# A change to a kernel

A Trainium2 kernel in raw Bass. Each change is traced through the code before it is run; then its result is given, and at the end why.

## The inputs

The reference program's inputs, by name, type and shape:

~~~text
L0_attn_x: float32 [2, 1024, 128]
L0_attn_W_attn: float32 [128, 384]
L0_attn_b_attn: float32 [384]
L0_attn_W_proj: float32 [128, 128]
L0_attn_b_proj: float32 [128]
L0_ffn_Wqkv: float32 [6, 128, 3072]
L0_ffn_q_scale: float32 [6, 64]
L0_ffn_k_scale: float32 [6, 64]
L0_ffn_Wo: float32 [6, 1024, 128]
L0_ffn_ln_g: float32 [6, 128]
L0_ffn_ln_b: float32 [6, 128]
L0_ffn_W1: float32 [6, 128, 682]
L0_ffn_b1: float32 [6, 682]
L0_ffn_W2: float32 [6, 341, 128]
L0_ffn_b2: float32 [6, 128]
~~~

## The kernel

This version passes the check below. Parts that the changes do not touch are left out, as marked.

~~~python
import concourse.bass as bass
from concourse import mybir
from contextlib import ExitStack
B, N, C, P = 2, 1024, 128, 128
TILES = B * N // P
PER_SEQ = N // P
DEPTH, HEADS, WIN = 6, 16, 32
D = 64
DA = C // HEADS
INNER = HEADS * D
FF = int(C * 4 * 2 / 3)
KEYS = WIN + P
HALF = P // 2
SPAN = HALF + WIN
FF_CHUNKS = [(0, 128), (128, 128), (256, FF - 256)]
CHUNKS = HEADS // 2
ROWS = 32
PER_ROW = ROWS // DA
SUPER = 4
SUPERS = TILES // SUPER
HB = 8 * D
PAR = 9
EPS = 1e-5
QK_AT, V_AT = [0, 1, 2, 4], [3, 5]
COLUMN = [0, INNER, HB, 2 * INNER, INNER + HB, 2 * INNER + HB]
def build(nc, x, Wa, ba, Wp, bp, Wqkv, Wo, scales, W1, W2, par, rope, ident, identb, mask, select, out):
    f32, f32r, bf16 = mybir.dt.float32, mybir.dt.float32r, mybir.dt.bfloat16
    ALU, ACT, AX = mybir.AluOpType, mybir.ActivationFunctionType, mybir.AxisListType
    ctx = ExitStack()
    with ctx:
        def sb(name, shape, dt=f32):
            return ctx.enter_context(nc.sbuf_tensor(name, shape, dt))
        def sem(name):
            return ctx.enter_context(nc.semaphore(name))
        x_nat = sb("x_nat", [P, TILES, C])
        nat2 = sb("nat2", [P, 2, TILES, C])
        y_nat, ln_nat = nat2[:, 0], nat2[:, 1]
        xA = sb("xA", [C, TILES + 1, P + 1])
        xB = sb("xB", [C, TILES + 1, P + 1])
        w_hi = sb("w_hi", [C, 3 * INNER], f32r)
        w_lo = sb("w_lo", [C, 3 * INNER], f32r)
        wo = sb("wo", [P, CHUNKS, C])
        w1 = sb("w1", [C, 2 * FF])
        w2 = sb("w2", [P, 3, C])
        vec = sb("vec", [P, PAR])
        scl = sb("scl", [P, 4, D])
        rope0 = sb("rope0", [P, 4, PER_SEQ, D])
        ropeL = sb("ropeL", [P, 4, TILES, D])
        idf = sb("idf", [P, P])
        idb = sb("idb", [P, P], mybir.dt.uint16)
        sel = sb("sel", [P, PER_ROW])
        bias_c = sb("bias_c", [P, 3])
        bias_q = sb("bias_q", [P, 1])
        msk = sb("msk", [P, TILES, SPAN], mybir.dt.uint16)
        vspace = sb("vspace", [P, 4 * INNER])
        vw = vspace[0:SPAN, :].rearrange("p (r h c) -> p r h c", r=2, h=2)
        at = [0]
        def first_only(columns):
            at[0] += columns
            return vspace[:, at[0] - columns:at[0]]
        wa = first_only(3 * C)
        bias_p = first_only(C)
        wp = first_only(C)
        xs0 = first_only(2 * P).rearrange("p (r q) -> p r q", r=2)
        vw1 = first_only(4 * C)[0:SPAN, :].rearrange("p (r h c) -> p r h c", r=2, h=2)
        prob1 = first_only(8 * SPAN).rearrange("p (h k) -> p h k", h=8)
        pT1 = first_only(8 * P)[0:SPAN, :].rearrange("p (h q) -> p h q", h=8)
        flat2 = nat2[:, :, :, :].rearrange("p a t c -> p (a t c)")
        wqkv = flat2[:, 0:3 * INNER]
        sq = flat2[:, 3 * INNER:3 * INNER + 2 * HB].rearrange("p (r c) -> p r c", r=2)
        shared = sb("shared", [P, 2 * HEADS * KEYS])
        wqkv0 = shared[:, 0:3 * INNER]
        kEach = shared[:, 3 * INNER:3 * INNER + 2 * PER_ROW * KEYS].rearrange("p (a h k) -> p a h k", a=2, h=PER_ROW)
        follows = sb("follows", [P, TILES])
        half_neg = sb("half_neg", [P, TILES])
        xs = sb("xs", [C, 2, P], f32r)
        xs_lo = sb("xs_lo", [C, 2, P], f32r)
        n2 = sb("n2", [P, 2, 8])
        n2c = sb("n2c", [P, 2, 8])
        rn = sb("rn", [P, 2, 8])
        tc_ = sb("tc_", [P, 2, HB])
        ts_ = sb("ts_", [P, 2, HB])
        tsum = sb("tsum", [P, 2, HB])
        w_nat = sb("w_nat", [P, 2, HB])
        qT = sb("qT", [P, 2, 8, P])
        kT = sb("kT", [P, 2, 8, KEYS])
        v_nat = sb("v_nat", [P, 2, INNER])
        nmax = sb("nmax", [P, 2, HEADS])
        prob = sb("prob", [P, 8, SPAN])
        lsum = sb("lsum", [P, 2, HEADS])
        linv = sb("linv", [P, 2, HEADS])
        pT = sb("pT", [SPAN, 8, P])
        o_nat = sb("o_nat", [P, 2, HB])
        oT = sb("oT", [P, 2, HB])
        used = 2 * 3 * SUPER * P
        xf = shared[:, used:used + 2 * SUPER * P].rearrange("p (a t q) -> p a t q", a=2, t=SUPER)
        used += 2 * SUPER * P
        xn = sb("xn", [P, SUPER, C])
        xnT = sb("xnT", [C, 2, SUPER * P])
        gl = shared[:, used:used + 2 * SUPER * P].rearrange("p (a q) -> p a q", a=2)
        hid = shared[:, 0:2 * 3 * SUPER * P].rearrange("p (a i q) -> p a i q", a=2, i=3)
        stats = sb("stats", [P, TILES, 6])
        mv = sb("mv", [P, TILES, 2])
        veps = sb("veps", [P, TILES])
        rstd = sb("rstd", [P, TILES])
        bank = [ctx.enter_context(nc.psum_tensor(f"bank{i}", [P, 512], f32)) for i in range(8)]
        PJ, SB, OB, YB = bank[0:2], bank[2:4], bank[5], bank[7]
        RING = {4: bank[4], 6: bank[6]}
        S1, QKV = (bank[2:4], bank[0:2]), bank[7]
        PROB1, PT1 = (prob[:, :, :], prob1), (pT[:, :, :], pT1)
        phase = sem("phase")
        x_in = [sem(f"x_in{s}") for s in range(SUPERS)]
        c_loaded = sem("c_loaded")
        scl_loaded, qkv_loaded, wo_loaded = sem("scl_loaded"), sem("qkv_loaded"), sem("wo_loaded")
        ffn_loaded = sem("ffn_loaded")
        edge = sem("edge")
        init_done = sem("init_done")
        rope_ready = sem("rope_ready")
        w_split, w_rest = sem("w_split"), sem("w_rest")
        n_eps, n_pow, n_norm, n_step = sem("n_eps"), sem("n_pow"), sem("n_norm"), sem("n_step")
        lnT_full, lnT_free = sem("lnT_full"), sem("lnT_free")
        a_bias, a_xs, a_pj = sem("a_bias"), sem("a_xs"), sem("a_pj")
        a_q, a_k, a_v, a_prev, a_keys = sem("a_q"), sem("a_k"), sem("a_v"), sem("a_prev"), sem("a_keys")
        a_s, a_max, a_p = sem("a_s"), sem("a_max"), sem("a_p")
        a_pt_full, a_pt_evac, a_pv = sem("a_pt_full"), sem("a_pt_evac"), sem("a_pv")
        a_seen, a_before = [sem("a_seen0"), sem("a_seen1")], [sem("a_before0"), sem("a_before1")]
        a_linv, a_o, a_ot_full, a_ot_evac = sem("a_linv"), sem("a_o"), sem("a_ot_full"), sem("a_ot_evac")
        a_wo, a_y = sem("a_wo"), sem("a_y")
        xs_ready, xs_rest = sem("xs_ready"), sem("xs_rest")
        pj_ready, pj_act, pj_dve = sem("pj_ready"), sem("pj_act"), sem("pj_dve")
        n2_ready, n2c_ready = sem("n2_ready"), sem("n2c_ready")
        pool_step, w_ready = sem("pool_step"), sem("w_ready")
        tp_full, tp_free, prev_ready = sem("tp_full"), sem("tp_free"), sem("prev_ready")
        s_ready, max_ready, p_ready = sem("s_ready"), sem("max_ready"), sem("p_ready")
        pt_full, pt_evac, pv_done = sem("pt_full"), sem("pt_evac"), sem("pv_done")
        v_seen = [sem("v_seen0"), sem("v_seen1")]
        v_prev = [sem("v_prev0"), sem("v_prev1")]
        linv_ready, o_evac = sem("linv_ready"), sem("o_evac")
        ot_full, ot_evac = sem("ot_full"), sem("ot_evac")
        wo_done, y_free = sem("wo_done"), sem("y_free")
        f_x, f_t1, f_st, f_eps, f_pow, f_xn, f_t2, f_xnT = (sem(n) for n in (
            "f_x", "f_t1", "f_st", "f_eps", "f_pow", "f_xn", "f_t2", "f_xnT"))
        f_gate, f_act, f_up, f_hid, f_down, f_out = (sem(n) for n in (
            "f_gate", "f_act", "f_up", "f_hid", "f_down", "f_out"))
        out_ready, out_stored = sem("out_ready"), sem("out_stored")
        CONSTS = 16 * 9
        def at_least(eng, s, value):
            if not (isinstance(value, int) and value <= 0):
                eng.wait_ge(s, value)
        def begin(eng, k):
            at_least(eng, phase, 4 * k)
        def end(eng):
            eng.drain().then_inc(phase, 1)
        T1, T2, GATE, UP, DOWN = bank[0:2], bank[6], (bank[2], bank[4]), (bank[3], bank[5]), bank[7]
        def tiles(eng, tile, close, base):
            tile(base, 0, 0, True, False)
            tile(base + 1, 1, 1, False, False)
            with eng.Fori(1, TILES // 2 - 1) as i:
                tile(base + i * 2, i * 2, 0, False, False)
                tile(base + i * 2 + 1, i * 2 + 1, 1, False, False)
            tile(base + TILES - 2, TILES - 2, 0, False, False)
            tile(base + TILES - 1, TILES - 1, 1, False, True)
            close(base + TILES - 1, TILES - 1, 1)
        def layers(eng, layer):
            layer(0, False)
            with eng.Fori(1, DEPTH - 1) as l:
                layer(l, False)
            layer(DEPTH - 1, True)
        def seen(t, p):
            return t * 16 + (32 if p == 0 else 16)
        def prev_in(t, p):
            return t * 8 + (0 if p == 0 else 8)
        block = ctx.enter_context(nc.Block())
        @block.sync
        def _(eng):
# ... lines 176 to 183 left out
            def move_first(t, p, last=False):
                eng.wait_ge(a_v, t + 1)
                at_least(eng, a_pv, t * 2 - 2)
                eng.dma_start(vw1[WIN:SPAN, p, 0, :], v_nat[0:HALF, p, 0:C]).then_inc(a_seen[p], 16)
                eng.dma_start(vw1[:, p, 1, :], v_nat[WIN:P, p, 0:C]).then_inc(a_seen[p], 16)
                if not last:
                    at_least(eng, a_pv, t * 2)
                    eng.dma_start(vw1[0:WIN, 1 - p, 0, :], v_nat[P - WIN:P, p, 0:C]).then_inc(a_before[1 - p], 16)
            def move_values(t, p, last=False):
                eng.wait_ge(pj_act, t * 6 + 6)
                at_least(eng, pv_done, t * 2 - 2)
                eng.dma_start(vw[WIN:SPAN, p, 0, :], v_nat[0:HALF, p, :]).then_inc(v_seen[p], 16)
                eng.dma_start(vw[:, p, 1, :], v_nat[WIN:P, p, :]).then_inc(v_seen[p], 16)
                if not last:
                    at_least(eng, pv_done, t * 2)
                    eng.dma_start(vw[0:WIN, 1 - p, 0, :], v_nat[P - WIN:P, p, :]).then_inc(v_prev[1 - p], 16)
            for l in range(DEPTH):
                t0 = l * TILES
                if l == 0:
                    eng.dma_start(scl[:, :, :], scales[l, :, :, :]).then_inc(scl_loaded, 16)
                    eng.dma_start(wqkv0, Wqkv[l, :, :]).then_inc(qkv_loaded, 16)
                    eng.dma_start(wo[:, :, :], Wo[l, :, :].rearrange("(i p) c -> p i c", p=P)).then_inc(wo_loaded, 16)
                    eng.dma_start(w1[:, :], W1[l, :, :]).then_inc(ffn_loaded, 16)
                    eng.dma_start(w2[:, :, :], W2[l, :, :].rearrange("(i p) c -> p i c", p=P)).then_inc(ffn_loaded, 16)
                    eng.dma_start(vec[:, :], par[l, :, :]).then_inc(ffn_loaded, 16)
                    move_first(0, 0)
                    move_first(1, 1)
                    with eng.Fori(1, TILES // 2 - 1) as i:
                        move_first(i * 2, 0)
                        move_first(i * 2 + 1, 1)
                    move_first(TILES - 2, 0)
                    move_first(TILES - 1, 1, True)
                    eng.wait_ge(phase, 4 * 3)
                move_values(t0, 0)
                if l < DEPTH - 1:
                    eng.wait_ge(rope_ready, 4 * (l + 1))
                    eng.dma_start(scl[:, :, :], scales[l + 1, :, :, :]).then_inc(scl_loaded, 16)
                    eng.wait_ge(w_rest, 3 * (l + 1))
                    eng.dma_start(wqkv, Wqkv[l + 1, :, :]).then_inc(qkv_loaded, 16)
                move_values(t0 + 1, 1)
                with eng.Fori(1, TILES // 2 - 1) as i:
                    move_values(i * 2 + t0, 0)
                    move_values(i * 2 + (t0 + 1), 1)
                move_values(t0 + TILES - 2, 0)
                move_values(t0 + TILES - 1, 1, l == DEPTH - 1)
                if l < DEPTH - 1:
                    eng.wait_ge(wo_done, 2 * TILES * (l + 1))
                    eng.dma_start(wo[:, :, :], Wo[l + 1, :, :].rearrange("(i p) c -> p i c", p=P)).then_inc(wo_loaded, 16)
                    eng.wait_ge(f_out, SUPERS * (l + 1))
                    eng.dma_start(w1[:, :], W1[l + 1, :, :]).then_inc(ffn_loaded, 16)
                    eng.dma_start(w2[:, :, :], W2[l + 1, :, :].rearrange("(i p) c -> p i c", p=P)).then_inc(ffn_loaded, 16)
                    eng.dma_start(vec[:, :], par[l + 1, :, :]).then_inc(ffn_loaded, 16)
            for s in range(SUPERS):
                eng.wait_ge(out_ready, s + 1)
                eng.dma_start(out[s * SUPER * P:(s + 1) * SUPER * P, :].rearrange("(t p) c -> p t c", p=P),
                              x_nat[:, s * SUPER:(s + 1) * SUPER, :]).then_inc(out_stored, 16)
            eng.wait_ge(out_stored, 16 * SUPERS)
        @block.gpsimd
        def _(eng):
            def pow_norm(k, g):
                eng.wait_ge(n_eps, k * SUPERS + g + 1)
                nc.gpsimd.tensor_tensor(rstd[:, g * SUPER:(g + 1) * SUPER], veps[:, g * SUPER:(g + 1) * SUPER],
                                        half_neg[:, 0:SUPER], ALU.pow).then_inc(n_pow, 1)
            nc.gpsimd.memset(half_neg[:, :], -0.5).then_inc(init_done, 1)
            nc.gpsimd.memset(follows[:, :], 1.0).then_inc(init_done, 1)
            nc.gpsimd.memset(vw1[0:WIN, 0, 0, :], 0.0).then_inc(init_done, 1)
            nc.gpsimd.memset(xA[:, :, :], 0.0).then_inc(init_done, 1)
            eng.wait_ge(init_done, 4)
            nc.gpsimd.memset(follows[:, 0:TILES:PER_SEQ], 0.0).then_inc(init_done, 1)
            pow_norm(0, 0)
            pow_norm(0, 1)
            nc.gpsimd.memset(kT[:, :, :, :], 0.0).then_inc(init_done, 1)
            pow_norm(0, 2)
            pow_norm(0, 3)
            nc.gpsimd.memset(xB[:, :, :], 0.0).then_inc(init_done, 1)
            nc.gpsimd.memset(w_nat[:, :, :], 0.0).then_inc(init_done, 1)
            eng.wait_ge(init_done, 8)
            def rotate(q_idx):
                for j in range(4):
                    r, Q = j % 2, q_idx + j
                    eng.wait_ge(n2c_ready, Q + 1)
                    nc.gpsimd.tensor_tensor(rn[:, r, :], n2c[:, r, :], half_neg[:, 0:8], ALU.pow).then_inc(pool_step, 1)
                    eng.wait_ge(pj_dve, Q + 1)
                    nc.gpsimd.tensor_tensor(tsum[:, r, :], tc_[:, r, :], ts_[:, r, :], ALU.add).then_inc(pool_step, 1)
                    eng.wait_ge(pool_step, Q * 2 + 2)
                    at_least(eng, tp_full, Q - 1)
                    nc.gpsimd.tensor_tensor(
                        w_nat[:, r, :].rearrange("p (h d) -> p h d", d=D), tsum[:, r, :].rearrange("p (h d) -> p h d", d=D),
                        rn[:, r, :].rearrange("p (h o) -> p h o", o=1).to_broadcast([P, 8, D]), ALU.mult).then_inc(w_ready, 1)
            end(eng)
            begin(eng, 1)
            def split_keys(t, p):
                if isinstance(t, int) and t == 0:
                    eng.wait_ge(c_loaded, CONSTS)
                eng.wait_ge(a_k, t + 1)
                eng.wait_ge(a_prev, t + 1)
                at_least(eng, a_s, t * 2 - 2)
                nc.gpsimd.tensor_tensor(
                    kEach[:, p, :, :], kT[:, p, 0, :].rearrange("p (o k) -> p o k", o=1).to_broadcast([P, PER_ROW, KEYS]),
                    sel[:, :].rearrange("p (h o) -> p h o", o=1).to_broadcast([P, PER_ROW, KEYS]),
                    ALU.mult).then_inc(a_keys, 1)
            def tables(l):
                for k in range(4):
                    table(l, k)
            def table(l, k):
                eng.wait_ge(scl_loaded, (l + 1) * 16)
                nc.gpsimd.tensor_tensor(
                    ropeL[:, k, :, :].rearrange("p (b t) d -> p b (t d)", b=B),
                    rope0[:, k, :, :].rearrange("p (o t) d -> p o (t d)", o=1).to_broadcast([P, B, PER_SEQ * D]),
                    scl[:, k, :].rearrange("p (o d) -> p o d", o=1).to_broadcast([P, TILES, D]),
                    ALU.mult).then_inc(rope_ready, 1)
            def rest(l, k, first=False):
                eng.wait_ge(w_split, l * 3 + k + 1)
                cols = slice(k * INNER, (k + 1) * INNER)
                nc.gpsimd.tensor_tensor(w_lo[:, cols], (wqkv0 if first else wqkv)[:, cols], w_hi[:, cols].bitcast(f32),
                                        ALU.subtract).then_inc(w_rest, 1)
            for t in range(TILES):
                split_keys(t, t % 2)
                if t in (3, 5, 7, 9):
                    table(0, (t - 3) // 2)
                if t in (11, 13):
                    rest(0, (t - 11) // 2, True)
            rest(0, 2, True)
            end(eng)
            begin(eng, 2)
            for k in (1, 2):
                for g in range(SUPERS):
                    pow_norm(k, g)
            nc.gpsimd.memset(vw[0:WIN, 0, 0, :], 0.0).then_inc(init_done, 1)
            eng.wait_ge(init_done, 9)
            end(eng)
            begin(eng, 3)
            rotate(0)
            def layer(l, last):
                with eng.Fori(1, TILES) as n:
                    rotate((n + l * TILES) * 4)
                for s in range(SUPERS):
                    F = l * SUPERS + s
                    eng.wait_ge(f_eps, F + 1)
                    nc.gpsimd.tensor_tensor(rstd[:, 0:SUPER], veps[:, 0:SUPER], half_neg[:, 0:SUPER], ALU.pow
                                            ).then_inc(f_pow, 1)
                    if not last and s in (1, 2):
                        for k in range(s - 1, 2 * s - 1):
                            rest(l + 1, k)
                if not last:
                    tables(l + 1)
                    rotate((l + 1) * TILES * 4)
            with eng.Fori(0, DEPTH - 1) as l:
                layer(l, False)
            layer(DEPTH - 1, True)
            for g in range(SUPERS):
                pow_norm(3, g)
        @block.scalar
        def _(eng):
            def lnT(k):
                for s in range(SUPERS):
                    K = k * SUPERS + s
                    eng.wait_ge(lnT_full, K + 1)
                    src = bank[s][:, :].rearrange("p (t q) -> p t q", t=SUPER)
                    tl = slice(s * SUPER, (s + 1) * SUPER)
                    nc.scalar.activation(xA[:, tl, 1:P + 1], src, ACT.Copy)
                    for j in range(SUPER):
                        n = s * SUPER + j + 1
                        if n % PER_SEQ:
                            nc.scalar.activation(xA[:, n, 0:1], src[:, j, P - 1:P], ACT.Copy)
            def copy_first(n, p):
                at_least(eng, a_pj, n - 1)
                nc.scalar.activation(xs0[:, p, :], xA[:, n, 1:P + 1], ACT.Copy).then_inc(a_xs, 1)
            def copy_input(n, p):
                lo = C // 2
                nc.scalar.activation(xs[0:lo, p, :], xA[0:lo, n, 1:P + 1], ACT.Copy).then_inc(xs_ready, 1)
                nc.scalar.activation(xs[lo:C, p, :], xA[lo:C, n, 0:P], ACT.Copy).then_inc(xs_ready, 1)
            def split(l, k, first=False):
                eng.wait_ge(qkv_loaded, (l + 1) * 16)
                if not first:
                    eng.wait_ge(pj_ready, l * (6 * TILES))
                cols = slice(k * INNER, (k + 1) * INNER)
                nc.scalar.activation(w_hi[:, cols], (wqkv0 if first else wqkv)[:, cols], ACT.Copy).then_inc(w_split, 1)
            def shifted(l, s):
                lo, tl = C // 2, slice(s * SUPER, (s + 1) * SUPER)
                eng.wait_ge(y_free, l * TILES + (s + 1) * SUPER)
                if s >= 2:
                    eng.wait_ge(edge, l + 1)
                    eng.wait_ge(f_t1, l * SUPERS + s - 1)
                nc.scalar.activation(xf[0:lo, s % 2, :, :], xB[0:lo, tl, 1:P + 1], ACT.Copy).then_inc(f_x, 1)
                nc.scalar.activation(xf[lo:C, s % 2, :, :], xB[lo:C, tl, 0:P], ACT.Copy).then_inc(f_x, 1)
            def qkv_first(t, p):
                eng.wait_ge(a_pj, t + 1)
                at_least(eng, a_s, t * 2 - 2)
                nc.scalar.activation(qT[:, p, 0, :], QKV[:, 0:P], ACT.Identity, scale=DA ** -0.5, bias=bias_q[:, 0:1]
                                     ).then_inc(a_q, 1)
                at_least(eng, a_keys, t - 1)
                at_least(eng, a_prev, t)
                nc.scalar.activation(kT[:, p, 0, WIN:KEYS], QKV[:, P:2 * P], ACT.Identity, bias=bias_c[:, 1:2]
                                     ).then_inc(a_k, 1)
                at_least(eng, a_seen[p], seen(t, p) - 32)
                at_least(eng, a_before[1 - p], t * 8 - (0 if p == 0 else 8))
                nc.scalar.activation(v_nat[:, p, 0:C], QKV[:, 2 * P:3 * P], ACT.Copy).then_inc(a_v, 1)
            def exps_first(t, p, G, b):
                eng.wait_ge(a_max, t * 4 + (2 * G + b + 1))
                at_least(eng, a_pt_full, t * 4 + (2 * G + b - 3))
                for i in range(4):
                    head = 8 * G + 4 * b + i
                    last = nc.scalar.activation(
                        PROB1[G][:, 4 * b + i, :], S1[G][b][:, i * SPAN:(i + 1) * SPAN], ACT.Exp,
                        bias=nmax[:, p, head:head + 1], accum_out=lsum[:, p, head:head + 1])
                last.then_inc(a_p, 1)
            def heads_out_first(t):
                eng.wait_ge(a_ot_full, t + 1)
                at_least(eng, a_wo, t)
                nc.scalar.activation(oT[:, 0, 0:P], RING[4][:, 0:P], ACT.Identity, bias=bias_c[:, 2:3]).then_inc(a_ot_evac, 1)
            def exps(t, p, G, b):
                eng.wait_ge(max_ready, t * 4 + (2 * G + b + 1))
                at_least(eng, pt_full, t * 4 + (2 * G + b - 1))
                for i in range(4):
                    head = 8 * G + 2 * i + b
                    last = nc.scalar.activation(
                        prob[:, 4 * b + i, :], SB[b][:, i * SPAN:(i + 1) * SPAN], ACT.Exp,
                        bias=nmax[:, p, 8 * G + 4 * b + i:8 * G + 4 * b + i + 1], accum_out=lsum[:, p, head:head + 1])
                last.then_inc(p_ready, 1)
            def probs_out(t, G, b, at):
                eng.wait_ge(pt_full, t * 4 + (2 * G + b + 1))
                at_least(eng, pv_done, t * 2 + G)
                nc.scalar.activation(pT[:, 4 * b:4 * b + 4, :], RING[at][0:SPAN, :].rearrange("p (h q) -> p h q", h=4),
                                     ACT.Copy).then_inc(pt_evac, 1)
            def square(t, j, fresh=False):
                eng.wait_ge(pj_ready, t * 6 + (QK_AT[j] + 1))
                if not (fresh and j < 2):
                    at_least(eng, n2_ready, t * 4 + (j - 1))
                nc.scalar.activation(sq[:, j % 2, :], PJ[QK_AT[j] % 2][:, :], ACT.Square).then_inc(pj_act, 1)
            def values(t, p, j):
                eng.wait_ge(pj_ready, t * 6 + (V_AT[j] + 1))
                at_least(eng, v_seen[p], seen(t, p) - 32)
                at_least(eng, v_prev[1 - p], t * 8 - (0 if p == 0 else 8))
                nc.scalar.activation(v_nat[:, p, j * HB:(j + 1) * HB], PJ[V_AT[j] % 2][:, :], ACT.Copy).then_inc(pj_act, 1)
            def heads_out_T(t, G, at):
                eng.wait_ge(ot_full, t * 2 + (G + 1))
                at_least(eng, wo_done, t * 2 + (G - 1))
                nc.scalar.activation(oT[:, G, :], RING[at][:, :], ACT.Copy).then_inc(ot_evac, 1)
            def heads_T(t, p, j, at):
                eng.wait_ge(tp_full, t * 4 + (j + 1))
                at_least(eng, s_ready, t * 2 - 2)
                src = RING[at][:, :].rearrange("p (g q) -> p g q", g=4)
                g0 = 4 * (j // 2)
                dst = qT[:, p, g0:g0 + 4, :] if j % 2 == 0 else kT[:, p, g0:g0 + 4, WIN:KEYS]
                nc.scalar.activation(dst, src, ACT.Copy).then_inc(tp_free, 1)
            eng.wait_ge(init_done, 8)
            lnT(0)
            end(eng)
            begin(eng, 1)
            copy_first(0, 0)
            copy_first(1, 1)
            eng.wait_ge(a_bias, 1)
            qkv_first(0, 0)
            copy_first(2, 0)
            qkv_first(1, 1)
            exps_first(0, 0, 0, 0)
            def tile_first(t, n, p, opening, closing):
                ahead = not (isinstance(n, int) and n >= TILES - 2)
                exps_first(t, p, 0, 1)
                exps_first(t, p, 1, 0)
                exps_first(t, p, 1, 1)
                if ahead:
                    qkv_first(t + 2, p)
                    copy_first(n + 3, 1 - p)
                if isinstance(n, int) and n in (0, 1, TILES - 2):
                    split(0, min(n, 2), True)
                if not opening:
                    heads_out_first(t - 1)
                if not closing:
                    exps_first(t + 1, 1 - p, 0, 0)
            tiles(eng, tile_first, lambda t, n, p: heads_out_first(t), 0)
            end(eng)
            begin(eng, 2)
            lnT(1)
            end(eng)
            begin(eng, 3)
            def start(t0, part):
                if part == 0:
                    copy_input(0, 0)
                    copy_input(1, 1)
                if part == 1:
                    square(t0, 0, True)
                    square(t0, 1, True)
                if part == 2:
                    square(t0, 2, True)
                    values(t0, 0, 0)
                if part == 3:
                    heads_T(t0, 0, 0, 6)
                    heads_T(t0, 0, 1, 4)
                    square(t0, 3, True)
                    values(t0, 0, 1)
            def layer(l, last):
                t0 = l * TILES
                def tile(t, n, p, opening, closing):
                    if closing:
                        shifted(l, 0)
                        shifted(l, 1)
                    exps(t, p, 0, 0)
                    if not closing:
                        square(t + 1, 0)
                    heads_T(t, p, 2, 6 if opening else 4)
                    if not opening:
                        heads_out_T(t - 1, 1, 6)
                    exps(t, p, 0, 1)
                    if not closing:
                        square(t + 1, 1)
                    heads_T(t, p, 3, 4)
                    if not closing and not (isinstance(n, int) and n == TILES - 2):
                        copy_input(n + 2, p)
                    probs_out(t, 0, 0, 6)
                    if not closing:
                        square(t + 1, 2)
                    probs_out(t, 0, 1, 4)
                    exps(t, p, 1, 0)
                    exps(t, p, 1, 1)
                    if closing:
                        normed_T(0)
                    else:
                        values(t + 1, 1 - p, 0)
# ... lines 504 to 513 left out
                def normed_T(s):
                    F = l * SUPERS + s
                    if s == 0:
                        eng.wait_ge(ffn_loaded, (l + 1) * 48)
                    eng.wait_ge(f_t2, F + 1)
                    if s >= 2:
                        eng.wait_ge(f_up, (F - 1) * 3)
                    nc.scalar.activation(xnT[:, s % 2, :], T2[:, :], ACT.Identity, scale=vec[:, 0:1],
                                         bias=vec[:, 1:2]).then_inc(f_xnT, 1)
                def gate(s, i):
                    m = FF_CHUNKS[i][1]
                    k, r = (l * SUPERS + s) * 3 + i, (s * 3 + i) % 2
                    eng.wait_ge(f_gate, k + 1)
                    if s * 3 + i >= 2:
                        eng.wait_ge(f_hid, k - 1)
                    nc.scalar.activation(gl[0:m, r, :], GATE[r][0:m, :], ACT.Gelu,
                                         bias=vec[0:m, 5 + i:6 + i]).then_inc(f_act, 1)
                def close(t, n, p):
                    gate(0, 0)
                    heads_out_T(t, 1, 4)
# ... lines 534 to 567 left out
        def _(eng):
            def settle(last):
                last.then_inc(n_step, 1)
                steps[0] += 1
                eng.wait_ge(n_step, steps[0])
            def moments(src, g):
                for n in range(g * SUPER, (g + 1) * SUPER):
                    last = nc.vector.bn_stats(stats[:, n, :], src[:, n, :])
                settle(last)
            def deviations(g):
                for n in range(g * SUPER, (g + 1) * SUPER):
                    last = nc.vector.bn_aggr(mv[:, n, :], stats[:, n, :])
                settle(last)
                gl4 = slice(g * SUPER, (g + 1) * SUPER)
                nc.vector.tensor_scalar(veps[:, gl4], mv[:, gl4, 1], EPS, None, ALU.add).then_inc(n_eps, 1)
            def normalise(src, k, g):
                eng.wait_ge(n_pow, k * SUPERS + g + 1)
                for n in range(g * SUPER, (g + 1) * SUPER):
                    last = nc.vector.tensor_scalar(ln_nat[:, n, :], src[:, n, :], mv[:, n, 0:1], rstd[:, n:n + 1],
                                                   ALU.subtract, ALU.mult)
                return last
            steps = [0]
            def maxima_first(t, p, G):
                for b in range(2):
                    eng.wait_ge(a_s, t * 2 + (G + 1))
                    nc.vector.tensor_reduce(nmax[:, p, 8 * G + 4 * b:8 * G + 4 * b + 4],
                                            S1[G][b][:, 0:4 * SPAN].rearrange("p (h k) -> p h k", h=4),
                                            AX.X, ALU.max, negate=True).then_inc(a_max, 1)
            def probs_first(t, G, b):
                eng.wait_ge(a_pt_full, t * 4 + (2 * G + b + 1))
                at_least(eng, a_pv, t * 2 + (G - 1))
                nc.vector.tensor_copy(PT1[G][:, 4 * b:4 * b + 4, :],
                                      RING[4 + 2 * b][0:SPAN, :].rearrange("p (h q) -> p h q", h=4)).then_inc(a_pt_evac, 1)
            def heads_out_first(t, p):
                eng.wait_ge(a_pv, t * 2 + 2)
                nc.vector.reciprocal(linv[:, p, :], lsum[:, p, :]).then_inc(a_linv, 1)
                eng.wait_ge(a_linv, t + 1)
                at_least(eng, a_ot_full, t)
                nc.vector.tensor_tensor(
                    o_nat[:, 0, 0:C].rearrange("p (h d) -> p h d", d=DA), OB[:, 0:C].rearrange("p (h d) -> p h d", d=DA),
                    linv[:, p, :].rearrange("p (h o) -> p h o", o=1).to_broadcast([P, HEADS, DA]),
                    ALU.mult).then_inc(a_o, 1)
            def residual_first(t, n):
                eng.wait_ge(a_wo, t + 1)
                nc.vector.tensor_tensor(y_nat[:, n, :], RING[6][:, 0:C], bias_p, ALU.add).then_inc(a_y, 1)
            def copy_prev_first(t, n, p):
                at_least(eng, a_k, t)
                at_least(eng, a_keys, t - 1)
                nc.vector.tensor_scalar(kT[:, p, 0, 0:WIN], kT[:, 1 - p, 0, P:KEYS], follows[:, bass.ds(n, 1)], None,
                                        ALU.mult).then_inc(a_prev, 1)
            def maxima(t, p, G):
                for b in range(2):
                    eng.wait_ge(s_ready, t * 2 + (G + 1))
                    nc.vector.tensor_reduce(nmax[:, p, 8 * G + 4 * b:8 * G + 4 * b + 4],
                                            SB[b][:, 0:4 * SPAN].rearrange("p (h k) -> p h k", h=4),
                                            AX.X, ALU.max, negate=True).then_inc(max_ready, 1)
            def heads_out(t, p, G):
                eng.wait_ge(pv_done, t * 2 + (G + 1))
                hs = slice(8 * G, 8 * G + 8)
                nc.vector.reciprocal(linv[:, p, hs], lsum[:, p, hs]).then_inc(linv_ready, 1)
                eng.wait_ge(linv_ready, t * 2 + (G + 1))
                nc.vector.tensor_tensor(
                    o_nat[:, G, :].rearrange("p (h d) -> p h d", d=D), OB[:, :].rearrange("p (h d) -> p h d", d=D),
                    linv[:, p, hs].rearrange("p (h o) -> p h o", o=1).to_broadcast([P, 8, D]),
                    ALU.mult).then_inc(o_evac, 1)
            def residual(t, n):
                eng.wait_ge(wo_done, t * 2 + 2)
                nc.vector.tensor_tensor(xB[:, n + 1, 0:1], YB[:, P - 1:P], xA[:, n, P:P + 1], ALU.add)
                nc.vector.tensor_tensor(xB[:, n, 1:P + 1], YB[:, 0:P], xA[:, n, 1:P + 1], ALU.add
                                        ).then_inc(y_free, 1)
            def copy_prev(t, n, p):
                at_least(eng, tp_free, t * 4)
                at_least(eng, s_ready, t * 2 - 2)
                nc.vector.tensor_scalar(kT[:, p, :, 0:WIN], kT[:, 1 - p, :, P:KEYS], follows[:, bass.ds(n, 1)], None,
                                        ALU.mult).then_inc(prev_ready, 1)
            def input_rest(t, n, p):
                eng.wait_ge(xs_ready, t * 2 + 2)
                for a, rows in ((1, slice(0, C // 2)), (0, slice(C // 2, C))):
                    nc.vector.tensor_tensor(xs_lo[rows, p, :], xA[rows, n, a:P + a], xs[rows, p, :].bitcast(f32),
                                            ALU.subtract).then_inc(xs_rest, 1)
            def rotary(t, n, j, fresh=False):
                Q, r, pj = t * 4 + j, j % 2, PJ[QK_AT[j] % 2]
                eng.wait_ge(pj_act, t * 6 + (QK_AT[j] + 1))
                if not (fresh and j < 2):
                    at_least(eng, w_ready, Q - 1)
                heads3 = "p (h d) -> p h d"
                nc.vector.tensor_reduce(n2[:, r, :], sq[:, r, :].rearrange(heads3, d=D), AX.X, ALU.add
                                        ).then_inc(n2_ready, 1)
                k = 2 * (j % 2)
                nc.vector.tensor_tensor(
                    tc_[:, r, :].rearrange(heads3, d=D), pj[:, :].rearrange(heads3, d=D),
                    ropeL[:, k, n, :].rearrange("p (o d) -> p o d", o=1).to_broadcast([P, 8, D]), ALU.mult)
                eng.wait_ge(n2_ready, Q + 1)
                nc.vector.tensor_scalar(n2c[:, r, :], n2[:, r, :], 1e-24, None, ALU.max).then_inc(n2c_ready, 1)
                for a in range(2):
                    lo, hi = a * (D // 2), (1 - a) * (D // 2)
                    last = nc.vector.tensor_tensor(
                        ts_[:, r, :].rearrange(heads3, d=D)[:, :, lo:lo + D // 2],
                        pj[:, :].rearrange(heads3, d=D)[:, :, hi:hi + D // 2],
                        ropeL[:, k + 1, n, lo:lo + D // 2].rearrange("p (o d) -> p o d", o=1
                                                                     ).to_broadcast([P, 8, D // 2]), ALU.mult)
                last.then_inc(pj_dve, 1)
            for g in range(SUPERS):
                eng.wait_ge(x_in[g], 16)
                moments(x_nat, g)
                deviations(g)
                if g:
                    normalise(x_nat, 0, g - 1).then_inc(n_norm, 1)
            normalise(x_nat, 0, SUPERS - 1).then_inc(n_norm, 1)
            end(eng)
            begin(eng, 1)
            eng.wait_ge(c_loaded, CONSTS)
            nc.vector.tensor_scalar(bias_q[:, :], bias_c[:, 0:1], DA ** -0.5, None, ALU.mult).then_inc(a_bias, 1)
            copy_prev_first(0, 0, 0)
            copy_prev_first(1, 1, 1)
            maxima_first(0, 0, 0)
            maxima_first(0, 0, 1)
            def tile_first(t, n, p, opening, closing):
                ahead = not (isinstance(n, int) and n >= TILES - 2)
                probs_first(t, 0, 0)
                if not opening:
                    heads_out_first(t - 1, 1 - p)
                if ahead:
                    copy_prev_first(t + 2, n + 2, p)
                probs_first(t, 0, 1)
                if not closing:
                    maxima_first(t + 1, 1 - p, 0)
                if not opening:
                    residual_first(t - 1, n - 1)
                if not closing:
                    maxima_first(t + 1, 1 - p, 1)
                if not opening:
                    eng.wait_ge(a_y, t)
                    nc.vector.bn_stats(stats[:, n - 1, :], y_nat[:, n - 1, :])
                probs_first(t, 1, 0)
                probs_first(t, 1, 1)
            def close(t, n, p):
                heads_out_first(t, p)
                residual_first(t, n)
                eng.wait_ge(a_y, t + 1)
                settle(nc.vector.bn_stats(stats[:, n, :], y_nat[:, n, :]))
            tiles(eng, tile_first, close, 0)
            end(eng)
            def add_up(g):
                g4 = slice(g * SUPER, (g + 1) * SUPER)
                settle(normalise(y_nat, 1, g))
                settle(nc.vector.tensor_tensor(x_nat[:, g4, :], x_nat[:, g4, :], ln_nat[:, g4, :], ALU.add))
                moments(x_nat, g)
                deviations(g)
            for g in range(SUPERS):
                deviations(g)
            for g in range(SUPERS):
                add_up(g)
                if g:
                    normalise(x_nat, 2, g - 1).then_inc(n_norm, 1)
            normalise(x_nat, 2, SUPERS - 1).then_inc(n_norm, 1)
            end(eng)
            begin(eng, 3)
            def start(l, part):
                t0 = l * TILES
                if part == 0:
                    input_rest(t0, 0, 0)
                    input_rest(t0 + 1, 1, 1)
                if part == 1:
                    eng.wait_ge(rope_ready, l * 4 + 4)
                    rotary(t0, 0, 0, True)
                if part == 2:
# ... lines 735 to 741 left out
            def final_moments(g):
                eng.wait_ge(lnT_free, g + 1)
                moments(y_nat, g)
                deviations(g)
            def layer(l, last):
                t0 = l * TILES
                def norm_stats(s):
                    F = l * SUPERS + s
                    eng.wait_ge(f_t1, F + 1)
                    for j in range(SUPER):
                        last = nc.vector.bn_stats(stats[:, j, :], T1[s % 2][:, j * C:(j + 1) * C])
                    eng.drain()
                    for j in range(SUPER):
                        last = nc.vector.bn_aggr(mv[:, j, :], stats[:, j, :])
                    last.then_inc(f_st, 1)
                    eng.wait_ge(f_st, F + 1)
                    nc.vector.tensor_scalar(veps[:, 0:SUPER], mv[:, 0:SUPER, 1], EPS, None, ALU.add).then_inc(f_eps, 1)
                def norm(s):
                    F = l * SUPERS + s
                    eng.wait_ge(f_pow, F + 1)
                    if s:
                        eng.wait_ge(f_t2, F)
                    for j in range(SUPER):
                        last = nc.vector.tensor_scalar(xn[:, j, :], T1[s % 2][:, j * C:(j + 1) * C], mv[:, j, 0:1],
                                                       rstd[:, j:j + 1], ALU.subtract, ALU.mult)
                    last.then_inc(f_xn, 1)
                def hidden(s, i):
                    m = FF_CHUNKS[i][1]
                    k, r = (l * SUPERS + s) * 3 + i, (s * 3 + i) % 2
                    eng.wait_ge(f_act, k + 1)
                    eng.wait_ge(f_up, k + 1)
                    nc.vector.scalar_tensor_tensor(hid[0:m, s % 2, i, :], UP[r][0:m, :], vec[0:m, 2 + i:3 + i],
                                                   gl[0:m, r, :], ALU.add, ALU.mult).then_inc(f_hid, 1)
                def output(s):
                    eng.wait_ge(f_down, l * SUPERS + s + 1)
                    y4 = DOWN[:, :].rearrange("p (t q) -> p t q", t=SUPER)
                    t4 = slice(s * SUPER, (s + 1) * SUPER)
                    nc.vector.scalar_tensor_tensor(xA[:, s * SUPER + 1:(s + 1) * SUPER + 1, 0:1], y4[:, :, P - 1:P],
                                                   vec[:, 8:9], xB[:, t4, P:P + 1], ALU.add, ALU.add)
                    nc.vector.scalar_tensor_tensor(xA[:, t4, 1:P + 1], y4, vec[:, 8:9], xB[:, t4, 1:P + 1],
                                                   ALU.add, ALU.add).then_inc(f_out, 1)
                def tile(t, n, p, opening, closing):
                    maxima(t, p, 0)
# ... lines 785 to 807 left out
                def close(t, n, p):
                    eng.wait_ge(y_free, t0 + PER_SEQ)
                    nc.vector.memset(xB[:, PER_SEQ, 0:1], 0.0).then_inc(edge, 1)
                    residual(t - 1, n - 1)
                    heads_out(t, p, 1)
                    residual(t, n)
# ... lines 814 to 847 left out
            def final_sum(g):
                g4 = slice(g * SUPER, (g + 1) * SUPER)
                settle(normalise(y_nat, 3, g))
                nc.vector.tensor_tensor(x_nat[:, g4, :], x_nat[:, g4, :], ln_nat[:, g4, :], ALU.add).then_inc(out_ready, 1)
            final_moments(2)
            final_sum(0)
# ... lines 854 to 857 left out
        def _(eng):
            def transposes(src, g):
                for j in range(SUPER):
                    last = nc.tensor.transpose(bank[g][:, j * P:(j + 1) * P], src(g * SUPER + j), idf[:, :])
                last.then_inc(lnT_full, 1)
            def transpose_norms(k):
                for g in range(SUPERS):
                    eng.wait_ge(n_norm, k * SUPERS + g + 1)
                    transposes(lambda n: ln_nat[:, n, :], g)
            def transpose_result(g):
                eng.wait_ge(f_out, (DEPTH - 1) * SUPERS + g + 1)
                transposes(lambda n: xA[:, n, 1:P + 1], g)
# ... lines 870 to 885 left out
            def transpose_probs_first(t, G, b):
                eng.wait_ge(a_p, t * 4 + (2 * G + b + 1))
                for i in range(4):
                    last = nc.tensor.transpose(RING[4 + 2 * b][0:SPAN, i * P:(i + 1) * P], PROB1[G][:, 4 * b + i, :], idf[:, :])
                last.then_inc(a_pt_full, 1)
# ... lines 891 to 904 left out
            def project_first(t, p):
                eng.wait_ge(a_xs, t + 1)
                at_least(eng, a_v, t)
                for k in range(2):
                    nc.tensor.matmul(QKV[:, k * P:(k + 1) * P], wa[:, k * C:(k + 1) * C], xs0[:, p, :], start=True, stop=True)
                nc.tensor.matmul(QKV[:, 2 * P:3 * P], xs0[:, p, :], wa[:, 2 * C:3 * C], start=True, stop=True
                                 ).then_inc(a_pj, 1)
            def transpose_out_first(t):
                eng.wait_ge(a_o, t + 1)
                nc.tensor.transpose(RING[4][:, 0:P], o_nat[:, 0, 0:C], idf[:, :]).then_inc(a_ot_full, 1)
            def project_out_first(t):
                eng.wait_ge(a_ot_evac, t + 1)
                nc.tensor.matmul(RING[6][:, 0:C], oT[:, 0, 0:P], wp, start=True, stop=True).then_inc(a_wo, 1)
# ... lines 918 to 947 left out
            def close_first(t, n, p):
                weigh_first(t, p, 1)
                eng.wait_ge(a_pt_evac, t * 4 + 3)
                transpose_out_first(t)
                eng.wait_ge(a_pt_evac, t * 4 + 4)
                project_out_first(t)
# ... lines 954 to 970 left out
            def transpose_probs(t, G, b, at):
                eng.wait_ge(p_ready, t * 4 + (2 * G + b + 1))
                for i in range(4):
                    last = nc.tensor.transpose(RING[at][0:SPAN, i * P:(i + 1) * P], prob[:, 4 * b + i, :], idf[:, :])
                last.then_inc(pt_full, 1)
# ... lines 976 to 989 left out
            def project(t, p, x, fresh=False):
                if x == 0:
                    eng.wait_ge(xs_rest, t * 2 + 2)
                if not (fresh and x < 2):
                    at_least(eng, pj_act, t * 6 + (x - 1))
                    if x in (0, 2, 3, 4):
                        at_least(eng, pj_dve, t * 4 + {0: 0, 2: 1, 3: 2, 4: 3}[x])
                hi, rest = w_hi[:, COLUMN[x]:COLUMN[x] + HB], w_lo[:, COLUMN[x]:COLUMN[x] + HB]
                nc.tensor.matmul(PJ[x % 2][:, :], xs[:, p, :], hi, start=True, stop=False)
                nc.tensor.matmul(PJ[x % 2][:, :], xs[:, p, :], rest, start=False, stop=False)
                nc.tensor.matmul(PJ[x % 2][:, :], xs_lo[:, p, :], hi, start=False, stop=True).then_inc(pj_ready, 1)
            def transpose_heads(t, j, at):
                eng.wait_ge(w_ready, t * 4 + (j + 1))
                for i in range(4):
                    last = nc.tensor.transpose(RING[at][:, i * P:(i + 1) * P], w_nat[:, j % 2, i * P:(i + 1) * P], idf[:, :])
                last.then_inc(tp_full, 1)
            def transpose_out(t, G, at):
                eng.wait_ge(o_evac, t * 2 + (G + 1))
                for i in range(4):
                    last = nc.tensor.transpose(RING[at][:, i * P:(i + 1) * P], o_nat[:, G, i * P:(i + 1) * P], idf[:, :])
                last.then_inc(ot_full, 1)
            def project_out(t, G):
                eng.wait_ge(ot_evac, t * 2 + (G + 1))
                if G == 0:
                    at_least(eng, y_free, t)
                for i in range(4):
                    last = nc.tensor.matmul(YB[:, 0:P], wo[:, 4 * G + i, :], oT[:, G, i * P:(i + 1) * P],
                                            start=G == 0 and i == 0, stop=G == 1 and i == 3)
                last.then_inc(wo_done, 1)
# ... lines 1019 to 1047 left out
            def layer(l, last):
                t0 = l * TILES
                def transpose_in(s):
                    F = l * SUPERS + s
                    eng.wait_ge(f_x, F * 2 + 2)
                    for j in range(SUPER):
                        last = nc.tensor.transpose(T1[s % 2][:, j * C:(j + 1) * C], xf[:, s % 2, j, :], idf[:, :])
                    last.then_inc(f_t1, 1)
                def transpose_normed(s):
                    eng.wait_ge(f_xn, l * SUPERS + s + 1)
                    for j in range(SUPER):
                        last = nc.tensor.transpose(T2[:, j * P:(j + 1) * P], xn[:, j, :], idf[:, :])
                    last.then_inc(f_t2, 1)
# ... lines 1061 to 1073 left out
                def down(s):
                    F = l * SUPERS + s
                    eng.wait_ge(f_hid, F * 3 + 3)
                    if s:
                        eng.wait_ge(f_out, F)
                    else:
                        eng.wait_ge(y_free, t0 + TILES)
                    for i, (_, m) in enumerate(FF_CHUNKS):
                        last = nc.tensor.matmul(DOWN[:, :], w2[0:m, i, :], hid[0:m, s % 2, i, :], start=i == 0, stop=i == 2)
                    last.then_inc(f_down, 1)
# ... lines 1084 to 1145 left out
                def close_layer(t, n, p):
                    gate_up(0, 0)
                    weigh_values(t, p, 1)
                    project_out(t, 0)
                    eng.wait_ge(ot_evac, t * 2 + 1)
                    transpose_out(t, 1, 4)
                    project_out(t, 1)
# ... lines 1153 to 1180 left out
def _constants():
# ... lines 1182 to 1185 left out
    t = np.arange(N, dtype=f)
    freqs = t[:, None] * inv_freq[None, :]
    freqs = np.concatenate([freqs, freqs], -1)
    base = (half + f(0.4 * D)) / f(1.4 * D)
    scale = base[None, :] ** ((t - f(N // 2)) / f(WIN // 2))[:, None]
    scale = np.concatenate([scale, scale], -1).astype(f)
    cos, sin = np.cos(freqs), np.sin(freqs)
# ... lines 1193 to 1195 left out
    rope = tabs.reshape(4, PER_SEQ, P, D).transpose(2, 0, 1, 3).astype(f)
    i = np.arange(P)[:, None]
    tile = np.arange(TILES)[:, None, None] % PER_SEQ
    key = np.arange(SPAN)[None, :] + np.where(i < HALF, -WIN, WIN)
    seen = (key <= i) & (key >= i - WIN)
    mask = np.where(seen[None] & ((key >= 0)[None] | (tile > 0)), 0.0, -1e30).transpose(1, 0, 2).astype(f)
    eye = np.eye(P, dtype=f)
    def bf16_bits(a):
        return (np.ascontiguousarray(a).view(np.uint32) >> 16).astype(np.uint16)
    return np.ascontiguousarray(rope), eye, bf16_bits(eye), bf16_bits(mask)
def kernel(L0_attn_x, L0_attn_W_attn, L0_attn_b_attn, L0_attn_W_proj, L0_attn_b_proj, L0_ffn_Wqkv, L0_ffn_q_scale,
# ... lines 1207 to 1210 left out
    A = np.ascontiguousarray
    rope, eye, eyeb, mask = _constants()
    def swap(s):
        return np.concatenate([s[:, D // 2:], s[:, :D // 2]], -1)
    qs, ks = np.asarray(L0_ffn_q_scale), np.asarray(L0_ffn_k_scale)
    scales = np.stack([qs, swap(qs), ks, swap(ks)], 1)
    scales = A(np.broadcast_to(scales[:, None], (DEPTH, P, 4, D)))
    par = np.zeros((DEPTH, P, PAR), np.float32)
    b1 = np.asarray(L0_ffn_b1)
# ... lines 1220 to 1225 left out
    ins = {
# ... lines 1227 to 1230 left out
        "identity": eye, "identity_bf16": eyeb, "mask": mask, "select": np.tile(np.repeat(np.eye(PER_ROW, dtype=np.float32), DA, 0), (P // ROWS, 1)),
    }
    nc = bacc.Bacc("TRN2", target_bir_lowering=False, num_devices=1)
    aps = [nc.dram_tensor(k, a.shape, mybir.dt.from_np(a.dtype), kind="ExternalInput").ap() for k, a in ins.items()]
    out = nc.dram_tensor("out", (B * N, C), mybir.dt.float32, kind="ExternalOutput").ap()
# ... lines 1236 to 1239 left out
~~~

## The check

Each version is built for the chip and then run in the instruction-level simulator with its race detector on. The run must end, and the outputs must be finite and agree with the reference within bounds. A version can fail by a data race, a semaphore race, a deadlock, NaN or inf, wrong values, a read of memory that it has not written, or a refusal by the build. The simulator fills memory that was never written with NaN and refuses most reads of bytes that still belong to an earlier tile.

## Change 1, to the kernel above

~~~diff
--- before.py
+++ after.py
@@ -75,7 +75,7 @@
         half_neg = sb("half_neg", [P, TILES])
         xs = sb("xs", [C, 2, P], f32r)
         xs_lo = sb("xs_lo", [C, 2, P], f32r)
-        n2 = sb("n2", [P, 2, 8])
+        n2 = sb("n2", [P, 2, 8, 2])
         n2c = sb("n2c", [P, 2, 8])
         rn = sb("rn", [P, 2, 8])
         tc_ = sb("tc_", [P, 2, HB])
@@ -427,7 +427,7 @@
                 g0 = 4 * (j // 2)
                 dst = qT[:, p, g0:g0 + 4, :] if j % 2 == 0 else kT[:, p, g0:g0 + 4, WIN:KEYS]
                 nc.scalar.activation(dst, src, ACT.Copy).then_inc(tp_free, 1)
-            eng.wait_ge(init_done, 8)
+            eng.wait_ge(init_done, 9)
             lnT(0)
             end(eng)
             begin(eng, 1)
@@ -651,14 +651,14 @@
                 if not (fresh and j < 2):
                     at_least(eng, w_ready, Q - 1)
                 heads3 = "p (h d) -> p h d"
-                nc.vector.tensor_reduce(n2[:, r, :], sq[:, r, :].rearrange(heads3, d=D), AX.X, ALU.add
+                nc.vector.tensor_reduce(n2[:, r, :, 0], sq[:, r, :].rearrange(heads3, d=D), AX.X, ALU.add
                                         ).then_inc(n2_ready, 1)
                 k = 2 * (j % 2)
                 nc.vector.tensor_tensor(
                     tc_[:, r, :].rearrange(heads3, d=D), pj[:, :].rearrange(heads3, d=D),
                     ropeL[:, k, n, :].rearrange("p (o d) -> p o d", o=1).to_broadcast([P, 8, D]), ALU.mult)
                 eng.wait_ge(n2_ready, Q + 1)
-                nc.vector.tensor_scalar(n2c[:, r, :], n2[:, r, :], 1e-24, None, ALU.max).then_inc(n2c_ready, 1)
+                nc.vector.tensor_reduce(n2c[:, r, :], n2[:, r, :, :], AX.X, ALU.max).then_inc(n2c_ready, 1)
                 for a in range(2):
                     lo, hi = a * (D // 2), (1 - a) * (D // 2)
                     last = nc.vector.tensor_tensor(
~~~

### Trace

1. The diff by hunk.
 - `n2` grows from `[P, 2, 8]` to `[P, 2, 8, 2]`: 64 to 128 bytes per partition.
 - The scalar engine's opening wait on `init_done` goes from 8 to 9, ahead of `lnT(0)` and its first `end(eng)`.
 - In `rotary`, the sum of squares is written to `n2[:, r, :, 0]`, a step of two elements.
 - The clamp `tensor_scalar(..., 1e-24, None, ALU.max)` becomes `tensor_reduce(n2c[:, r, :], n2[:, r, :, :], AX.X, ALU.max)`, so slot 1 of each pair is meant to hold the floor. Semaphores `n2_ready` and `n2c_ready` keep their counts.

2. Space, bytes per partition.
 - `x_nat` 8192, `nat2` 16384, `xA` and `xB` 17544, `w_hi` and `w_lo` 24576: 66696.
 - `wo` 4096, `w1` 2728, `w2` 1536, `vec` 36, `scl` 1024, `rope0` 8192, `ropeL` 16384: 100692.
 - `idf`, `idb`, `sel`, biases 800; `msk` 3072; `vspace` 16384; `shared` 20480; `follows` and `half_neg` 128: 141556.
 - `xs` pair 2048, the three norm tiles 192, four rotary tiles 16384, `qT` 8192, `kT` 10240, `v_nat` 8192: 186804.
 - `nmax`, `prob`, `lsum`, `linv` 3456; `pT`, `o_nat`, `oT` 12288; `xn` and `xnT` 6144; `stats`, `mv`, `veps`, `rstd` 640: 209332.
 - Adding 64 gives 209396. The Trainium skill's SBUF page gives about 208 KiB usable, 212992 bytes, so the new tile fits.

3. Are the new operands legal? `n2[:, r, :, 0]` is `[P, 8]` fp32 in SBUF, step 2, start a multiple of 4 bytes. The second reduce takes `[P, 8, 2]` over X into `[P, 8]`. Both are free-axis fp32 reductions with partitions in dim 0, as the neighbouring `tensor_reduce` has. No build refusal shows here.

4. Which increments bring `init_done` to 9? The gpsimd stream, in order:
 - `half_neg` 1, `follows` 2, `vw1[0:WIN, 0, 0, :]` 3, `xA` 4, then `eng.wait_ge(init_done, 4)`;
 - `follows[:, 0:TILES:PER_SEQ]` 5, `kT` 6, `xB` 7, `w_nat` 8, then `eng.wait_ge(init_done, 8)`.
 The ninth is `nc.gpsimd.memset(vw[0:WIN, 0, 0, :], 0.0).then_inc(init_done, 1)`, which stands after `begin(eng, 2)`, and its own wait there is for 9. The diff adds no memset and no other increment.

5. Can gpsimd reach that ninth increment while scalar waits for it? `begin(eng, k)` is `at_least(eng, phase, 4 * k)`, and each `end(eng)` adds 1 after a drain. For `begin(eng, 1)` gpsimd needs phase 4. The printed `end` calls of phase 0 belong to gpsimd, scalar and vector, with the tensor engine's among its left-out lines; the count of 4 matches those four compute engines. Scalar's `end(eng)` follows `lnT(0)`, which follows `eng.wait_ge(init_done, 9)`. Phase therefore stops at 3 at most, `begin(eng, 1)` is not passed, and `begin(eng, 2)`, which needs 8, lies further off. The cycle is scalar on `init_done` 9, gpsimd on phase 4, scalar on its own `end`.

6. Could a left-out line supply the ninth? Gpsimd's section is printed whole, and the passing code's waits at 4, 8 and 9 match its nine memsets exactly. A hidden tenth increment, landing in phase 0 and unordered with gpsimd's own, would make the unchanged gpsimd wait for 8 ambiguous. Nothing printed points to one.

7. Could tensor work let scalar through? `transpose_norms` waits on `n_norm` and raises `lnT_full`; vector needs `n_pow`, which gpsimd raises in `pow_norm(0, 0..3)` before its `end`. All of that completes, and none of it touches `init_done`. Vector then stops at `begin(eng, 1)` as well.

8. Remaining place: who writes `n2[:, :, :, 1]`? The only printed write is to index 0; no memset of `n2` exists in gpsimd or in printed vector code. The max-reduce of phase 3 would read never-written bytes, NaN in the simulator. It needs `begin(eng, 3)`, phase 12, so it is not reached. Outside the `fresh` calls with `j < 2`, reuse of `n2[:, r]` by parity stays ordered: the DVE read raises `n2c_ready`, and the next write at that parity follows `w_ready` for `Q - 1`, which comes after it.

9. Ranking: the unmet wait for 9 comes in phase 0 and holds on every schedule; the unwritten floor lies in phase 3 behind it. The forecast is a hang, with scalar blocked before `lnT(0)`.

Verdict before the run: it deadlocks (chance of passing: 2 in 100).

### Result

The version deadlocked.

~~~text
DeadlockException: Deadlock detected!
simulate(): machine quiescent with 5 timeline(s) still parked — deadlock:
  The program has branches, so an instruction said to be still to come may never run.
  Core 0: ACT is stuck at I-975 (EventSemaphore, just before kernel.py:344): init_done (Sem111) is 8 and must be >= 9. PL I-683 (Memset, kernel.py:312) would add 1, but comes 50 instructions after I-589, where PL is stuck.
  Core 0: SP is stuck at I-72 (DMACopy, kernel.py:187): a_v (Sem126) is 0 and must be >= 1. ACT I-1005 (Activation, kernel.py:381) would add 1, but comes 26 instructions after I-975, where ACT is stuck; 5 more instructions would add to it.
  Core 0: PL is stuck at I-589 (EventSemaphore, just before kernel.py:281): phase (Sem100) is 3 and must be >= 4. ACT I-997 (Drain, just before kernel.py:351) would add 1, but comes 20 instructions after I-975, where ACT is stuck; 8 more instructions would add to it.
  Core 0: DVE is stuck at I-3672 (EventSemaphore, just before kernel.py:680): phase (Sem100) is 3 and must be >= 4. PL I-665 (Drain, just before kernel.py:245) would add 1, but comes 40 instructions after I-589, where PL is stuck; 8 more instructions would add to it.
  Core 0: PE is stuck at I-6544 (EventSemaphore, just before kernel.py:909): phase (Sem100) is 3 and must be >= 4. PL I-665 (Drain, just before kernel.py:245) would add 1, but comes 40 instructions after I-589, where PL is stuck; 8 more instructions would add to it.
~~~

## Trying a fix

Steps 4 and 5 found this: ACT parks at init_done 8 of 9, and Pool's memset at line 312 lies behind Pool's phase wait, 3 of 4. The missing increment belongs to step 8's missing floor, so one phase-0 memset of `n2[:, :, :, 1]` supplies both; Pool's later counts move up.

~~~diff
--- before.py
+++ after.py
@@ -258,5 +258,6 @@
             nc.gpsimd.memset(xB[:, :, :], 0.0).then_inc(init_done, 1)
             nc.gpsimd.memset(w_nat[:, :, :], 0.0).then_inc(init_done, 1)
-            eng.wait_ge(init_done, 8)
+            nc.gpsimd.memset(n2[:, :, :, 1], 1e-24).then_inc(init_done, 1)
+            eng.wait_ge(init_done, 9)
             def rotate(q_idx):
                 for j in range(4):
@@ -311,5 +312,5 @@
                     pow_norm(k, g)
             nc.gpsimd.memset(vw[0:WIN, 0, 0, :], 0.0).then_inc(init_done, 1)
-            eng.wait_ge(init_done, 9)
+            eng.wait_ge(init_done, 10)
             end(eng)
             begin(eng, 3)
~~~

Nine increments now precede Pool's first `end(eng)`, so scalar passes its wait, and the `vw` memset becomes the tenth, matched by Pool's wait for 10. The floor is written in phase 0 and read in phase 3, where the max of each pair equals the old clamp. `rotary` never writes slot 1, and no tile grows further. The remaining risks are an unprinted wait on `init_done` and the strided operands, both small. Chance of passing: 93 in 100.

The patched version passed the check.

The run confirms that the nine `init_done` increments before gpsimd's first `end(eng)` meet scalar's wait, and that the values agree; the patched version was not run on a chip. The patch cures the fault and gives up no part of the change. No run tested the move to `eng.wait_ge(init_done, 10)` alone, nor the floor without the increment. The same memset could stand earlier among gpsimd's opening memsets.

## Why change 1 failed

The rule, that an increment must not stand behind a barrier which its waiter can help to pass only after the wait, comes from the code and the message. Before the change scalar waited for the count that gpsimd's opening memsets reach in phase 0, and the floor was an immediate of `tensor_scalar`. A chip would be harmed too: the wait can never be met there, and the Trainium skill's page on debugging hangs names unsatisfiable semaphore waits as a usual cause (not run).

The trace in hindsight. Steps 4 and 5 decided it, and both hold.

Step 2's sum recounts to 209332, and 209396 with the larger `n2`. Step 5 took the tensor engine's `end` from left-out lines; the message settles it, since `phase` stands at 3 while scalar has not reached its drain. Step 6's doubt about a hidden increment is settled by `init_done` at 8.

Step 8 named a second fault, slot 1 of `n2`, which no printed line writes; some of the vector engine's lines are left out. No run showed it, because it lay behind the hang. The patched version does not have it: its memset fills `n2[:, :, :, 1]` with 1e-24 in phase 0.

To carry over. When a change raises a wait's threshold, count the increments that come before every barrier the waiter itself must still help to pass after that wait. When a constant is moved into a buffer, find the instruction that writes it there.
